# A change to a kernel

A Trainium2 kernel in raw Bass. Each change is traced through the code before it is run; then its result is given, and at the end why.

## The inputs

From the reference program:

~~~python
kernel_name = 'mk_decoder_postln_d1_seqx_r4_9ef18f'
~~~

The reference program's inputs, by name, type and shape:

~~~text
x: float32 [16, 128, 256]
ctx_1024: float32 [16, 128, 256]
L0_attn_wq_lin: float32 [256, 256]
L0_attn_bq_lin: float32 [256]
L0_attn_wk_lin: float32 [256, 256]
L0_attn_bk_lin: float32 [256]
L0_attn_wv_lin: float32 [256, 256]
L0_attn_bv_lin: float32 [256]
L0_attn_wq_loc: float32 [256, 256]
L0_attn_bq_loc: float32 [256]
L0_attn_wk_loc: float32 [256, 256]
L0_attn_bk_loc: float32 [256]
L0_attn_wv_loc: float32 [256, 256]
L0_attn_bv_loc: float32 [256]
L0_attn_wo: float32 [256, 256]
L0_attn_bo: float32 [256]
L0_attn_wg1: float32 [768, 256]
L0_attn_bg1: float32 [256]
L0_attn_wg2: float32 [256, 256]
L0_attn_bg2: float32 [256]
L0_attn_rel_bias: float32 [129, 16]
L0_attn_ln_g: float32 [256]
L0_attn_ln_b: float32 [256]
L0_xattn_Wq: float32 [256, 256]
L0_xattn_Wk: float32 [256, 256]
L0_xattn_Wv: float32 [256, 256]
L0_xattn_Wo: float32 [256, 256]
L0_ffn_router_weight: float32 [32, 256]
L0_ffn_router_bias: float32 [32]
L0_ffn_gate_w: float32 [32, 128, 256]
L0_ffn_up_w: float32 [32, 128, 256]
L0_ffn_down_w: float32 [32, 256, 128]
L0_ffn_shared_gate_w: float32 [256, 256]
L0_ffn_shared_up_w: float32 [256, 256]
L0_ffn_shared_down_w: float32 [256, 256]
~~~

## The kernel

This version passes the check below. Parts that the changes do not touch are left out, as marked.

~~~python
from contextlib import ExitStack
import concourse.bass as bass
import numpy as np
from concourse import mybir
F32 = mybir.dt.float32
F16 = mybir.dt.float16
BF16 = mybir.dt.bfloat16
ALU = mybir.AluOpType
ACT = mybir.ActivationFunctionType
AX_X = mybir.AxisListType.X
U32 = mybir.dt.uint32
P = 128
D = 256
KT = D // P
NB = 16
# ... lines 16 to 25 left out
EI = 128
EW = 6 * EI
PIECES = ((0, 1, 2), (3, 4))
NCH = NB // 2
FIRST_SH = 17
# ... lines 31 to 43 left out
NEG = -1e30
# ... lines 45 to 51 left out
C_SG, C_SU, C_SD = 1024, 1280, 1536
# ... lines 53 to 55 left out
FRONT_WORDS = 28 * D + 4 * VROW
# ... lines 57 to 63 left out
W_PIECES = [(0, c * WCHUNK, WCHUNK) for c in (*FIRST_PIECES, *range(NPROJ, W1COLS // WCHUNK))] + [(1, c, 228) for c in range(0, W2COLS, 228)]
# ... lines 65 to 68 left out
def wait(eng, sem, value):
    if not isinstance(value, int) or value > 0:
        eng.wait_ge(sem, value)
def live(n, count=NB):
# ... lines 73 to 75 left out
def unrolled(lag, step, count=NB):
    for i in range(count + lag):
        step(i, i % 2, i // 2)
class Turns:
    def __init__(self, orders, lags, reads, emptied, counts={}, every={}):
        self.orders, self.lags, self.reads, self.emptied, self.counts, self.every = orders, lags, reads, emptied, counts, every
    def wait(self, pe, use, n):
        i = n + self.lags[use]
        for order in self.orders:
            k = order.index(use) if use in order else 0
            while use in order and i + k // len(order) >= 0:
                k -= 1
                prev = order[k % len(order)]
                tile = i + k // len(order) - self.lags[prev]
                each = self.every.get(prev, 1)
                if 0 <= tile < self.counts.get(prev, NB) and (tile + 1) % each == 0:
                    pe.wait_ge(self.emptied[prev], self.reads.get(prev, 1) * (tile + 1) // each)
                    break
def decoder_kernel(nc, x, ctx_t, wcat, vecs, rowvecs, rel_bias, consts, masks, experts, rbias_d, out):
    es = ExitStack()
    with es:
        def sb(name, shape, dt=F32, st=es):
            return st.enter_context(nc.sbuf_tensor(name, shape, dt))
        stage_sems = []
        def sem(name):
            stage_sems.append(nc.alloc_semaphore(name=name))
            return stage_sems[-1]
        banks = [es.enter_context(nc.psum_tensor(f"bank{i}", [P, 512], F32)) for i in range(8)]
# ... lines 104 to 118 left out
        front = sb("front", [P, FRONT_WORDS], F16)
# ... lines 120 to 142 left out
        front_filled = {u: sem(f"xps_{u}") for u in ("XT", "XPQ", "XPK", "XPV")}
        front_emptied = {u: sem(f"xrd_{u}") for u in ("XT", "XPQ", "XPK", "XPV")}
# ... lines 145 to 158 left out
        with ExitStack() as st:
# ... lines 160 to 221 left out
            LAGS = {"PJ3": 3, "P0": 4, "PJ4": 2, "P1": 4, "KV0": 4, "KV1": 4, "PJ1": 3, "TT": 5, "WO": 7, "S0": 3, "S1": 3, "S2": 3,
                    "S3": 3, "Z2": 6, "P2": 4, "PJ2": 2, "PJ5": 2, "T": 0, "P3": 4, "Z1": 5, "NUM": 4}
            ORDERS = [["PJ4", "S3"],
# ... lines 225 to 255 left out
            with nc.Block() as block:
                @block.sync
                def _(sp):
                    def piece(c):
                        t, col, width = W_PIECES[c]
# ... lines 261 to 290 left out
                def _(pool):
# ... lines 292 to 304 left out
                    def low_part(c):
                        t, col, width = W_PIECES[c]
# ... lines 307 to 426 left out
                def _(act):
                    def high_part(c):
                        t, col, width = W_PIECES[c]
                        act.wait_ge(w_in[c % WB], 16 * (c // WB + 1))
                        act.activation(w_parts[0][t][:, :, col:col + width], wst[:, c % WB, :, 0:width], ACT.Copy).then_inc(w_hi_done, 1)
                    for c in range(3):
                        t, col, width = W_PIECES[c]
# ... lines 434 to 482 left out
                    def exps(n, g):
                        if live(n):
                            act.wait_ge(sc_part[g], (GH - 1) * (n + 1))
                            act.wait_ge(sc_rd[g], n + 1)
                            for j in range(GH):
                                done = act.activation(sc[:, g, j], sc[:, g, j], ACT.Exp, bias=mn[:, n % 2, g, j:j + 1], scale=-1.0)
# ... lines 489 to 602 left out
                def _(dve):
                    def low_part(c):
                        t, col, width = W_PIECES[c]
# ... lines 606 to 674 left out
                    def maxes(n, g):
                        if live(n):
# ... lines 677 to 680 left out
                            for j in range(GH):
                                dve.tensor_tensor_reduce(
                                    out=sc[:, g, j], in0=sc_bank[g][:, j * P:(j + 1) * P], in1=rel[:, g, j],
                                    scale=-1.0, scalar=-NEG, op0=ALU.add, op1=ALU.min, accum_out=mn[:, n % 2, g, j:j + 1]
# ... lines 685 to 743 left out
                            dve.scalar_tensor_tensor(xk_lo[:, n, :, b], front_room["XPK"][:, 0:D].rearrange("p (k t) -> p k t", k=KT), par[:, b:b + 1],
                                                     xk_hi[:, n, :, b], ALU.mult, ALU.subtract).then_inc(front_emptied["XPK"], 1)
# ... lines 746 to 786 left out
                def _(pe):
# ... lines 788 to 790 left out
                    def scores(n):
                        if live(n):
# ... lines 793 to 797 left out
                            for m in range(KT):
                                for t, (qq, kk) in enumerate(((q_hi, k_hi), (q_hi, k_lo), (q_lo, k_hi))):
                                    for j in range(NG):
                                        r = slice(32 * j, 32 * j + 32)
                                        done = pe.matmul(sc_bank[j][:, m * 2 * P:(m + 1) * 2 * P], qq[r, s, m],
# ... lines 803 to 887 left out
                    def gate1(n):
                        if live(n):
# ... lines 890 to 894 left out
                            for m in range(KT):
                                t = 0
                                for w, hp in ((w_hi, 0), (w_lo, 0), (w_hi, 1)):
                                    for k in range(6):
                                        part = (lwT_hi, lwT_lo)[hp][:, s, k] if k < 4 else hT[:, n, hp, k - 4]
                                        col = C_WG1 + (k // 2) * D + m * P
# ... lines 901 to 947 left out
                    W, C = (w2_hi, w2_lo), (c_hi, c_lo)
# ... lines 949 to 1007 left out
        c.sem, c.banks, c.x_rows, c.y_rows = sem, banks, x_rows, y_rows
        c.xs, c.xT, c.w_hi, c.w_lo = xs, hT, w2_hi, w2_lo
# ... lines 1010 to 1015 left out
        c.front_filled, c.front_emptied, c.front = front_filled, front_emptied, front
# ... lines 1017 to 1019 left out
        c.count = sb("count", [P, NE])
        c.pad_block, c.padded = pad_block, padded
        c.scattered = [sem(f"scattered{k}") for k in range(RR)]
        c.fill_row, c.fill_r, c.filled = sb("fill_row", [P, NE], U32), sem("fill_r"), [sem(f"filled{k}") for k in range(PAD_GROUPS)]
# ... lines 1024 to 1026 left out
def chain(eng, sem, per, n):
    done = [0]
    def link(instruction):
        done[0] += 1
        instruction.then_inc(sem, 1)
        eng.wait_ge(sem, per * n + done[0])
        assert done[0] <= per
# ... lines 1034 to 1036 left out
def cross_attention(nc, c, ctx_t, experts, consts, rbias_d, out):
    sem, banks, xs, w_hi, w_lo, ident, par, neghalf = c.sem, c.banks, c.xs, c.w_hi, c.w_lo, c.ident, c.par, c.neghalf
# ... lines 1039 to 1041 left out
    x1, x1T, cst, c_hi, c_lo = c.x1, c.x1T, c.cst, c.c_hi, c.c_lo
    xq_hi, xq_lo, xk_hi, xk_lo, xv, xv_heads = c.xq_hi, c.xq_lo, c.xk_hi, c.xk_lo, c.xv, c.xv_heads
    shared = c
# ... lines 1045 to 1053 stand in the diff
        xmv = s2("xmv", [P, 2, 2])
        xvar = s2("xvar", [P, 2, 1])
        xrstd = s2("xrstd", [P, 2, 1])
        xshift = s2("xshift", [P, 2, 1])
# ... lines 1058 to 1081 stand in the diff
            return room[u][:, 0:D].rearrange("p (k t) -> p k t", k=KT)
        def of_heads(u):
            return room[u][:, 0:D].rearrange("p (h d) -> p h d", h=NH)
# ... lines 1085 to 1127 left out
        with ExitStack() as until_tiles:
            def s2u(name, shape, dt=F32):
                return until_tiles.enter_context(nc.sbuf_tensor(name, shape, dt))
# ... lines 1131 to 1135 left out
        layer = expert_layer(nc, c, st, consts, out)
# ... lines 1137 to 1143 left out
        def pad_rows(eng, kind, first, end):
            eng.wait_ge(shared.fill_r, 1)
            eng.wait_ge(shared.padded, 32)
            _, rows = nc.values_load_multi_w_load_instructions(
                shared.fill_row[0:1, first:end], engines=[kind], min_val=0, max_val=NE * CAP - P,
                skip_runtime_bounds_check_because="an expert's rows start at a multiple of CAP and are at most CAP - P")
            for e, v in enumerate(rows, first):
                eng.dma_start(shared.x_rows[bass.ds(v, P), :].rearrange("(a b) w -> a (b w)", a=PAD_PARTS),
                              shared.pad_block.rearrange("(a b) w -> a (b w)", a=PAD_PARTS)).then_inc(shared.filled[e * PAD_GROUPS // NE], 16)
        with nc.Block() as block:
            @block.sync
            def _(sp):
# ... lines 1156 to 1163 left out
                def spread_rows(n):
                    if live(n):
                        q = n % RR
                        sp.wait_ge(xhl_lo, n + 1)
                        wait(sp, shared.scattered[q], 16 * TOPK * (n // RR))
                        sp.dma_start(rows4[:, q, :, 0:D], xhl[:, n % 4].bitcast(U32).rearrange("p s d -> p (s d)").unsqueeze(1).to_broadcast([P, TOPK, D])
                                     ).then_inc(spread[q], 16)
                for i in range(NB + 7):
                    context(i + 1)
                    spread_rows(i - 7)
# ... lines 1174 to 1180 stand in the diff
                for t, v in ((gsum[:, :, NGRP:], PAD), (grep[:], PAD), (cand[:, :, NE:], PAD), (crep[:], PAD)):
                    pool.memset(t, v).then_inc(ones_set, 1)
                def c_low(n):
                    if FRONT <= n < NB:
                        pool.wait_ge(chi_r, n + 1)
                        wait(pool, filled["XPK"], n - 1)
                        wait(pool, filled["XPV"], n - 1)
                        pool.tensor_tensor(c_lo[:, n % 2], cst[:, n % 2], c_hi[:, n % 2], ALU.subtract).then_inc(clo_r, 1)
                def we_low(n):
                    if live(n):
                        k = 0
                        for j, piece in enumerate(PIECES[k]):
                            pool.wait_ge(we_hi_done[k], len(PIECES[k]) * n + j + 1)
                            pool.tensor_tensor(pair(shared.we_lo, piece, n), arrived(piece), pair(shared.we_hi, piece, n), ALU.subtract
                                               ).then_inc(we_lo_done[k], 1)
                def pow_(n):
                    if live(n):
# ... lines 1198 to 1200 left out
                        pool.tensor_scalar(xvar[:, s], xmv[:, s, 1:2], LN_EPS, None, ALU.add).then_inc(xln_var, 1)
# ... lines 1202 to 1204 left out
                        pool.tensor_scalar(xshift[:, s], xmv[:, s, 0:1], xrstd[:, s], -1.0, ALU.mult, ALU.mult).then_inc(xln_shift, 1)
                def xhl_low(n):
                    if live(n):
                        pool.wait_ge(xhl_hi, n + 1)
                        pool.tensor_tensor(xhl[:, n % 4, 1], xs[:, n], xhl[:, n % 4, 0], ALU.subtract).then_inc(xhl_lo, 1)
# ... lines 1210 to 1233 left out
            def _(act):
# ... lines 1235 to 1266 left out
                def minT_(n):
                    if live(n):
# ... lines 1269 to 1271 left out
                        act.activation(minT[:], room["MT"][:].bitcast(BF16)[:, 0:P], ACT.Copy).then_inc(emptied["MT"], 1)
                def exps(n, g):
                    if live(n):
                        act.wait_ge(xscT_ps[g], n + 1)
                        wait(act, xpv_ps, 4 * n - 2 + 2 * (g // 2))
                        act.activation(pT[:, g], scT_bank[g][:].rearrange("p (h q) -> p h q", h=GH), ACT.Exp, scale=-1.0).then_inc(xp_r[g], 1)
                def oT_(n):
                    if live(n):
                        act.wait_ge(xpv_ps, 4 * (n + 1))
                        wait(act, xo_ps, n)
                        act.activation(oT[:], room["OT"][:], ACT.Copy).then_inc(emptied["OT"], 1)
                def aT_high(n):
                    if live(n):
                        act.wait_ge(filled["XT2"], n + 1)
                        wait(act, filled["XWO"], n - 1)
                        act.activation(aT[:, n % 2, 0], features("XT2"), ACT.Copy).then_inc(aThi_r, 1)
                def x2(n):
                    if live(n):
                        s = n % 2
                        act.wait_ge(xln_shift, n + 1)
                        act.activation(xs[:, n], room["XWO"][:, 0:D], ACT.Identity, scale=xrstd[:, s], bias=xshift[:, s]).then_inc(x2_ready, 1)
                def xhl_high(n):
                    if live(n):
                        act.wait_ge(x2_ready, n + 1)
                        wait(act, filled["TX"], n - 3)
                        wait(act, spread[(n - 4) % RR], 16 * ((n - 4) // RR + 1))
                        act.activation(xhl[:, n % 4, 0], xs[:, n], ACT.Copy).then_inc(xhl_hi, 1)
                def x2T_(n):
                    if live(n):
                        act.wait_ge(filled["TX"], n + 1)
                        act.activation(shared.xT[:, n], flipped("TX"), ACT.Copy).then_inc(emptied["TX"], 1)
                def logits_exp(n):
                    if live(n):
# ... lines 1305 to 1332 stand in the diff
                    exps(i - 3, 0)
                    exps(i - 3, 1)
                    exps(i - 3, 2)
# ... lines 1336 to 1343 stand in the diff
                dve.wait_ge(rc_in, 64)
                dve.wait_ge(ones_set, 4)
                dve.tensor_copy(shared.count[:], shared.first[:]).then_inc(count_set, 1)
# ... lines 1347 to 1352 left out
                def min_parts(n):
                    if live(n):
# ... lines 1355 to 1359 left out
                        dve.tensor_tensor(min_hl[:, :, GH:2 * GH], mnx[:, n % 2], min_hl[:, :, 0:GH], ALU.subtract).then_inc(min_lo_r, 1)
                def xk_low(n):
                    if FRONT <= n < NB:
                        wait(dve, xscT_ps[NG - 1], n - 1)
                        dve.wait_ge(xkhi_r, 2 * (n + 1))
                        for b in range(2):
                            dve.scalar_tensor_tensor(xk_lo[:, n % 2, :, b], features("XPK"), par[:, b:b + 1], xk_hi[:, n % 2, :, b],
                                                     ALU.mult, ALU.subtract).then_inc(emptied["XPK"], 1)
                def xq_low(n):
                    if FRONT <= n < NB:
                        dve.wait_ge(xqhi_r, n + 1)
                        dve.scalar_tensor_tensor(xq_lo[:, n % 2], features("XPQ"), -QK_SCALE, xq_hi[:, n % 2], ALU.mult, ALU.subtract
                                                 ).then_inc(emptied["XPQ"], 1)
                def x1T_low(n):
                    if FRONT_X <= n < NB:
                        dve.wait_ge(x1hi_r, n + 1)
                        dve.tensor_tensor(x1T[:, n % 2, 1], features("XT"), x1T[:, n % 2, 0], ALU.subtract).then_inc(emptied["XT"], 1)
# ... lines 1377 to 1379 left out
                        dve.tensor_tensor(aT[:, n % 2, 1], features("XT2"), aT[:, n % 2, 0], ALU.subtract).then_inc(emptied["XT2"], 1)
# ... lines 1381 to 1398 left out
                def st(n):
                    if live(n):
                        s = n % 2
                        dve.wait_ge(filled["XWO"], n + 1)
                        wait(dve, xln_mv, n - 1)
                        dve.bn_stats(xstats[:, s], room["XWO"][:, 0:D]).then_inc(xln_stat, 1)
                        dve.wait_ge(xln_stat, n + 1)
                        wait(dve, x2_ready, n - 1)
                        dve.bn_aggr(xmv[:, s], xstats[:, s]).then_inc(xln_mv, 1)
# ... lines 1408 to 1452 left out
                def weights(n):
                    if pair_done(n):
                        link = chain(dve, weight_step, WEIGHT_STEPS, n // 2)
                        dve.wait_ge(mask_step, MASK_STEPS * (n // 2 + 1))
                        link(dve.scalar_tensor_tensor(wraw[:], cout[:, :, 0:NE], TAKEN, score[:], ALU.is_equal, ALU.mult))
                        link(dve.tensor_reduce(wsum[:], wraw[:], AX_X, ALU.add))
                        link(dve.tensor_scalar(wsum[:], wsum[:], 1e-20, None, ALU.add))
                        link(dve.reciprocal(winv[:], wsum[:]))
                        link(dve.scalar_tensor_tensor(wt[:], wraw[:], ROUTE_SCALE, winv[:].unsqueeze(2).to_broadcast([P, 2, NE]), ALU.mult, ALU.mult))
                def places(n):
                    if pair_done(n):
                        link = chain(dve, place_step, PLACE_STEPS, n // 2)
                        dve.wait_ge(filled["CN"], n // 2 + 1)
                        link(dve.tensor_tensor(slots[:], room["CN"][:, 0:2 * NE].rearrange("p (s e) -> p s e", s=2),
                                               shared.count[:].unsqueeze(1).to_broadcast([P, 2, NE]), ALU.add))
                        dve.tensor_tensor(shared.count[:], room["CN"][:, 2 * NE:3 * NE], shared.count[:], ALU.add).then_inc(emptied["CN"], 1)
                        link(dve.tensor_tensor(ykey[:], slots[:], selc[:], ALU.mult))
                        dve.wait_ge(emptied["CN"], n // 2 + 1)
                def slots_(n):
                    if pair_done(n):
# ... lines 1473 to 1476 left out
                        dve.tensor_scalar(slot_ix[:, n - 1:n + 1], y8[:, :, 0:TOPK], -1.0, None, ALU.add).then_inc(slot_step, 1)
                        for b in (n - 1, n):
                            wait(dve, shared.scattered[b % RR], 16 * TOPK * (b // RR))
                            dve.tensor_copy(rows4[:, b % RR, :, D:D + 1], dest_f[:, b].unsqueeze(2)).then_inc(slot_step, 1)
                def payload(n):
                    if pair_done(n):
# ... lines 1483 to 1485 left out
                        dve.wait_ge(pay_step, start + 1)
                        dve.tensor_tensor(wpick[:], wpick[:], wt[:].unsqueeze(2).to_broadcast([P, 2, TOPK, NE]), ALU.mult).then_inc(pay_step, 1)
# ... lines 1488 to 1510 stand in the diff
                    mins(i - 3, 3)
# ... lines 1512 to 1525 stand in the diff
                    groups(i - 6)
# ... lines 1527 to 1533 stand in the diff
                        layer.count_tiles(dve)
                    if i == NB + 8:
                        layer.add_up_tiles(dve)
                    if i == NB + 9:
                        layer.tables(dve)
                layer.on_vector(dve)
            @block.tensor
            def _(pe):
                pe.wait_ge(shared.front_set, 4)
                pe.wait_ge(rc_in, 64)
                pe.wait_ge(shared.id16_r, 1)
                pe.wait_ge(shared.idb_r, 3 + GH)
                W = (w_hi, w_lo)
                C = (c_hi, c_lo)
                def products(u, lhs, rhs, tiles, width, first=True):
                    for m in range(tiles):
                        t = 0
                        for x_, y_ in ((0, 0), (0, 1), (1, 0)):
                            for k in range(KT):
                                last = pe.matmul(room[u][:, m * width:(m + 1) * width], lhs(x_, k, m), rhs(y_, k, m),
                                                 start=first and t == 0, stop=t == 5)
                                t += 1
                    last.then_inc(filled[u], 1)
                def flip(u, source):
                    for part in range(2):
                        for k in range(KT):
                            last = pe.transpose(flipped(u)[:, part, k], source[:, part, k * P:(k + 1) * P], shared.ident16[:])
                    last.then_inc(filled[u], 1)
                def x1_T(n):
                    if FRONT_X <= n < NB:
                        wait_turn(pe, "XT", n)
# ... lines 1565 to 1583 left out
                def scores(n, groups):
                    if live(n):
# ... lines 1586 to 1590 left out
                        for m in range(KT):
                            for t, (qq, kk) in enumerate(PRODUCTS):
                                for j in groups:
                                    r = slice(32 * j, 32 * j + 32)
                                    done = pe.matmul(sc_bank[j][:, m * 2 * P:(m + 1) * 2 * P], qq[r, s, m],
                                                     kk[r, s, m].rearrange("p b t -> p (b t)"), start=t == 0, stop=t == 2)
                                    if m == KT - 1 and t == 2:
                                        done.then_inc(xsc_ps[j], 1)
# ... lines 1599 to 1603 left out
                def scores_T(n, groups):
                    if live(n):
# ... lines 1606 to 1609 left out
                        for m in range(KT):
                            for b in range(2):
                                at = slice((2 * m + b) * P, (2 * m + b + 1) * P)
                                for t, (qq, kk) in enumerate(PRODUCTS):
# ... lines 1614 to 1616 left out
                                for j in groups:
                                    r = slice(32 * j, 32 * j + 32)
                                    done = pe.matmul(scT_bank[j][:, at], pick_min[r, 2 * m + b], minT[r], start=False, stop=True)
                                    if m == KT - 1 and b == 1:
                                        done.then_inc(xscT_ps[j], 1)
                def weighted(n, g, m):
                    if live(n):
                        if m == 0:
                            pe.wait_ge(xp_r[g], n + 1)
                            pe.wait_ge(xp_r[g + 1], n + 1)
# ... lines 1627 to 1632 stand in the diff
                            last = pe.matmul(room["OT"][VW * k:VW * (k + 1), r * P:(r + 1) * P],
                                             xv[:, n % 2, (4 * r + k) * (HD + 1):(4 * r + k) * (HD + 1) + VW], pT[:, j, 2 * m + b],
                                             start=True, stop=True)
                        last.then_inc(xpv_ps, 1)
                def heads_back(n):
                    if live(n):
                        pe.wait_ge(emptied["OT"], n + 1)
                        wait(pe, xpv_rd, n)
                        for r in range(4):
                            last = pe.transpose(o_bank[:, r * P:(r + 1) * P], oT[:, r * P:(r + 1) * P], ident[:])
                        last.then_inc(xo_ps, 1)
# ... lines 1644 to 1649 stand in the diff
                        last.then_inc(filled["XT2"], 1)
                def out_proj(n):
                    if live(n):
                        wait_turn(pe, "XWO", n)
                        pe.wait_ge(emptied["XT2"], n + 1)
                        pe.matmul(room["XWO"][:, 0:D], ident[:], xs[:, n], start=True, stop=False)
                        products("XWO", lambda s, k, m: aT[:, n % 2, s, k], lambda s, k, m: W[s][:, k, C_XO:C_XO + D], 1, D, first=False)
                def x2_T(n):
                    if live(n):
                        wait_turn(pe, "TX", n)
                        pe.wait_ge(xhl_lo, n + 1)
                        flip("TX", xhl[:, n % 4])
                def logits(n):
                    if live(n):
                        wait_turn(pe, "LG", n)
                        pe.wait_ge(emptied["TX"], n + 1)
                        t = 0
                        for x_, y_ in ((0, 0), (0, 1), (1, 0)):
                            for k in range(KT):
                                last = pe.matmul(room["LG"][:, 0:NE], shared.xT[:, n, x_, k], W[y_][:, k, C_RT:C_RT + NE], start=t == 0, stop=t == 5)
                                t += 1
                        last.then_inc(filled["LG"], 1)
                def counts(n):
                    if pair_done(n):
                        wait_turn(pe, "CN", n)
                        pe.wait_ge(mask_step, MASK_STEPS * (n // 2 + 1))
                        CN = room["CN"]
                        for at, parts in ((0, ((shared.tri16, 0),)), (NE, ((shared.tri16, 1), (shared.ones16, 0))), (2 * NE, ((shared.ones16, 0), (shared.ones16, 1)))):
# ... lines 1678 to 1701 stand in the diff
                    k_proj(i - 2)
                    weighted(i - 4, 0, 0)
# ... lines 1704 to 1712 left out
                    counts(i - 7)
                    scores_T(i - 3, (0, 1))
# ... lines 1715 to 1725 stand in the diff
                    pe.wait_ge(we_lo_done[k], len(PIECES[k]) * NB)
                layer.on_tensor(pe, lambda bank: bank is room["SD"] and pe.wait_ge(emptied["SD"], NCH))
def expert_layer(nc, c, st, consts, out):
    sem, banks, xs, W, ident, neghalf = c.sem, c.banks, c.xs, (c.w_hi, c.w_lo), c.ident, c.neghalf
    E = (c.we_hi, c.we_lo)
    U = 6
# ... lines 1732 to 1740 left out
    def s3(name, shape, dt=F32):
        return st.enter_context(nc.sbuf_tensor(name, shape, dt))
# ... lines 1743 to 1750 left out
    after = s3("after", [P, NE])
# ... lines 1752 to 1758 left out
    with ExitStack() as before_tail:
        def s3t(name, shape, dt=F32):
            return before_tail.enter_context(nc.sbuf_tensor(name, shape, dt))
# ... lines 1762 to 1790 left out
    GT_BANK = [b[:].bitcast(F16)[:, 0:2 * D].rearrange("p (s k t) -> p s k t", s=2, k=KT) for b in banks[5:8]]
    TR_BANK = [b[:, D:D + P] for b in banks[5:8]]
    GU_BANK, DN_BANK = banks[0:3], banks[3:5]
# ... lines 1794 to 1796 left out
    ix_r = sem("ix_r")
# ... lines 1798 to 1804 left out
    def on_sync(sp, read_up_to, pad_rows):
        for q in range(RR):
            sp.wait_ge(c.scattered[q], 16 * TOPK * len(range(q, NB, RR)))
        sp.wait_ge(c.padded, 32)
        rows = [e * CAP for e in range(NE)]
        for n in range(NT):
            if n in LATE_PADS:
                pad_rows(*LATE_PADS[n])
            if n < NE and n % (NE // PAD_GROUPS) == 0:
                sp.wait_ge(c.filled[n * PAD_GROUPS // NE], 16 * NE // PAD_GROUPS)
            if n == NE:
                sp.wait_ge(tab_ready, 2)
            if n >= NE and n % REGS == 0:
                _, rows = nc.values_load_multi_w_load_instructions(
                    tile_row[0:1, n - NE:n - NE + REGS], engines=[mybir.EngineType.SP], min_val=0, max_val=NE * CAP,
                    skip_runtime_bounds_check_because="the table's rows are at most NE * CAP")
            if n < G:
                read_up_to((4 * RW * (n + 1) - 1) // (2 * 2 * KT * P))
            if by_expert(n - G):
                sp.wait_ge(yo_r, n - G + 1)
            elif by_table(n - G):
                sp.wait_ge(eh_r, n - G + 1)
                sp.wait_ge(ix_r, n - G + 1)
            sp.dma_start(xg[:, n % G], c.x_rows[bass.ds(rows[n % REGS] if n >= NE else rows[n], P), :]).then_inc(gathered[n % G], 16)
        for q in range(YO):
            sp.wait_ge(stored[q], 16 * len(range(q, NT, YO)))
        for n in range(NB):
            wait(sp, ya_r, n - YS + 1)
            wait(sp, yb_r, n - YS + 1)
            sp.dma_start(yg[:, n % YS], c.y_rows[n * P * TOPK:(n + 1) * P * TOPK, :].rearrange("(p k) d -> p (k d)", k=TOPK)
                         ).then_inc(y_in[n % YS], 16)
        for p in range(4):
# ... lines 1837 to 1844 stand in the diff
            n = i
            if live(n):
                pool.wait_ge(y_in[n % YS], 16 * (n // YS + 1))
                wait(pool, ysum_ps, n - 1)
                pool.tensor_tensor(ya[:, n % 2], yg[:, n % YS, 0:D], yg[:, n % YS, D:2 * D], ALU.add).then_inc(ya_r, 1)
# ... lines 1850 to 1855 left out
    def on_scalar(act):
        def tile(i, s, h):
            n = i - L_GT
            if live(n, NT):
# ... lines 1860 to 1863 left out
                act.activation(gT[:, n % U], GT_BANK[n % len(GT_BANK)], ACT.Copy).then_inc(gt_r, 1)
            for n in due(i, L_HI):
                wait(act, dn_ps, n - U + 1)
                if by_expert(n):
                    act.wait_ge(eh_r, n + 1)
                    act.activation(eh_hi[:, n % U], eh[:, n % U], ACT.Copy).then_inc(ehhi_r, 1)
                else:
                    act.wait_ge(tr_ps, n - NE + 1)
                    act.wait_ge(gt_ps, min(n + L_TR + 1, NT))
                    act.activation(eh_hi[:, n % U], TR_BANK[(n + L_TR) % len(TR_BANK)], ACT.Copy).then_inc(ehhi_r, 1)
# ... lines 1874 to 1917 left out
    def on_vector(dve):
# ... lines 1919 to 1952 left out
        def final(i, p, h):
# ... lines 1954 to 1959 left out
            if live(n):
# ... lines 1961 to 1969 left out
                dve.tensor_scalar(fvar[:, q], fmv[:, n % 4, 1:2], LN_EPS, None, ALU.add).then_inc(f_var, 1)
            n = i - 2
            if live(n):
                dve.wait_ge(f_rstd, n + 1)
                wait(dve, fin_r, n - 3)
                dve.tensor_scalar(fshift[:, n % 4], fmv[:, n % 4, 0:1], frstd[:, n % 4], -1.0, ALU.mult, ALU.mult).then_inc(fshift_r, 1)
        unrolled(2, final)
    def on_tensor(pe, shared_done):
        def products(o, lhs, rhs, tiles, width):
            for m in range(tiles):
                t = 0
                for x_, y_ in ((0, 0), (0, 1), (1, 0)):
                    for k in range(KT):
                        done = pe.matmul(o[:, m * width:(m + 1) * width], lhs(x_, k, m), rhs(y_, k, m),
                                         start=t == 0, stop=t == 5)
                        t += 1
            return done
        owners = [e * EI for e in range(NE)]
        def tile(i, s, h):
# ... lines 1989 to 1992 left out
            if live(n, NT):
                if n == NE:
                    pe.wait_ge(tab_ready, 2)
                if n >= NE and n % REGS == 0:
                    _, values = nc.values_load_multi_w_load_instructions(
                        tile_e[0:1, n - NE:n - NE + REGS], engines=[mybir.EngineType.PE], min_val=0, max_val=(NE - 1) * EI,
                        skip_runtime_bounds_check_because="the table's values are at most (NE - 1) * EI")
# ... lines 2000 to 2005 stand in the diff
                             ).then_inc(gu_ps, 1)
                else:
                    t = 0
                    for x_, y_ in ((0, 0), (1, 0), (0, 1)):
                        for k in range(KT):
                            done = pe.matmul(GU_BANK[n % len(GU_BANK)][:, 0:2 * EI].rearrange("p (m w) -> p m w", m=2), gT[:, n % U, x_, k],
                                             E[y_][k][:, :, bass.ds(e, EI)], start=t == 0, stop=t == 5)
                            t += 1
                    done.then_inc(gu_ps, 1)
            wait(pe, gt_r, min(i - len(GT_BANK) + 1, NT))
# ... lines 2016 to 2019 left out
                pe.wait_ge(eh_r, n + 1)
                pe.transpose(TR_BANK[i % len(TR_BANK)], eh[:, n % U], ident[:]).then_inc(tr_ps, 1)
# ... lines 2022 to 2029 stand in the diff
                                            c.ident16[:])
                done.then_inc(gt_ps, 1)
            for n in due(i, L_DN):
                e = owners[n]
                H = (eh_hi, eh_lo)
# ... lines 2035 to 2038 left out
                for t, (x_, y_) in enumerate(((0, 0), (1, 0), (0, 1))):
                    done = pe.matmul(DN_BANK[n % 2][:, 0:D].rearrange("p (h w) -> p h w", h=2), H[x_][:, n % U], E[y_][KT][:, :, bass.ds(e, EI)],
                                     start=t == 0, stop=t == 2)
                done.then_inc(dn_ps, 1)
# ... lines 2043 to 2050 left out
    layer = Shared()
    layer.on_sync, layer.on_gpsimd, layer.on_scalar, layer.on_vector, layer.on_tensor = on_sync, on_gpsimd, on_scalar, on_vector, on_tensor
    layer.count_tiles, layer.add_up_tiles, layer.tables = count_tiles, add_up_tiles, tables
    return layer
# ... lines 2055 to 2095 left out
~~~

## The check

Each version is built for the chip and then run in the instruction-level simulator with its race detector on. The run must end, and the outputs must be finite and agree with the reference within bounds. A version can fail by a data race, a semaphore race, a deadlock, NaN or inf, wrong values, a read of memory that it has not written, or a refusal by the build. The simulator fills memory that was never written with NaN and refuses most reads of bytes that still belong to an earlier tile. The race detector takes semaphore waits and drains, with what follows from them, as order. Queue order serves between TensorE's matmuls and transposes, except in the row-tile case below; on another engine it does not order a compute instruction's write after an earlier compute instruction's read, whatever the distance. It also counts as data races, when nothing orders them, two engines on one PSUM bank and 32-partition quadrant, reads included; two matmuls from different row tiles of one tiling mode into one bank and quadrant; and two Pool instructions in which different Q7 cores both read or both write the same 16 partitions, the cores being counted from each operand's start partition. A wait on an engine's compute instruction covers its earlier compute instructions. Most reads of SBUF or PSUM bytes last written under another tensor's name are refused, padding included.

## Change 1, to the kernel above

~~~diff
--- before.py
+++ after.py
@@ -1045,9 +1045,9 @@
     with ExitStack() as st:
         def s2(name, shape, dt=F32):
             return st.enter_context(nc.sbuf_tensor(name, shape, dt))
-        shid = c.front[:, 0:4 * D].bitcast(F32).rearrange("p (b k t) -> p b k t", b=2, k=KT)
-        sh_hi = c.front[:, 4 * D:6 * D].rearrange("p (b k t) -> p b k t", b=2, k=KT)
-        sh_lo = c.front[:, 6 * D:8 * D].rearrange("p (b k t) -> p b k t", b=2, k=KT)
+        shid = c.front[:, 0:4 * D].bitcast(F32)
+        sh_hi = c.front[:, 4 * D:6 * D].rearrange("p (k b t) -> p k b t", b=2, k=KT)
+        sh_lo = c.front[:, 6 * D:8 * D].rearrange("p (k b t) -> p k b t", b=2, k=KT)
         mnx = s2("mnx", [P, 2, NG, GH])
         rsx = s2("rsx", [P, 2, NH])
         xstats = s2("xstats", [P, 2, 6])
@@ -1058,24 +1058,24 @@
         o_bank, shared_banks = banks[4], banks[0:4] + banks[5:8]
         o_heads = o_bank[:].rearrange("p (h d) -> p h d", h=NH)
         LAGS = {"XT": 0, "XPQ": 2, "XPK": 2, "XPV": 3, "S0": 3, "S1": 3, "S2": 3, "S3": 3, "MT": 3, "T0": 3, "T1": 3, "T2": 3, "T3": 3,
-                "OT": 4, "XT2": 5, "XWO": 5, "TX": 6, "LG": 6, "CN": 7, "GU0": FIRST_SH, "GU1": FIRST_SH, "SD": FIRST_SH + 1}
+                "OT": 4, "XT2": 5, "XWO": 5, "TX": 6, "LG": 6, "CN": 7, "SD": FIRST_SH + 1}
         ORDERS = [["S0", "TX", "LG", "T0"],
-                  ["S1", "XT2", "T1", "GU1"],
-                  ["S2", "XPV", "T2"],
+                  ["S1", "XT2", "T1"],
+                  ["S2", "XPV", "T2", "SD"],
                   ["S3", "MT", "T3"],
-                  ["OT", "GU0"],
+                  ["OT"],
                   ["XPQ", "CN", "XWO"],
-                  ["XPK", "XT", "SD"]]
+                  ["XPK", "XT"]]
         room = {u: shared_banks[[u in order for order in ORDERS].index(True)] for u in LAGS}
         sc_bank, scT_bank = [room[f"S{g}"] for g in range(NG)], [room[f"T{g}"] for g in range(NG)]
         x2_ready = sem("x2_ready")
         assert all(room[u] is bank for u, bank in (("XPQ", banks[6]), ("XPK", banks[7]), ("XPV", banks[2])))
         filled = {u: c.front_filled[u] if u in c.front_filled else sem(f"xps_{u}") for u in LAGS}
         emptied = {u: x2_ready if u == "XWO" else c.front_emptied[u] if u in c.front_emptied else sem(f"xrd_{u}") for u in LAGS}
-        wait_turn = Turns(ORDERS, LAGS, {"XPK": 2, "GU0": 2, "GU1": 2}, emptied, {"GU0": NCH, "GU1": NCH, "SD": NCH}, {"CN": 2}).wait
+        wait_turn = Turns(ORDERS, LAGS, {"XPK": 2}, emptied, {"SD": NCH}, {"CN": 2}).wait
+        gate_ps, up_ps, tanh_r, gate_rd, up_rd = sem("gate_ps"), sem("up_ps"), sem("tanh_r"), sem("gate_rd"), sem("up_rd")
         shhi_r, shlo_r = sem("shhi_r"), sem("shlo_r")
-        def gate_up(b, j):
-            return room[f"GU{b}"][:, j * D:(j + 1) * D].rearrange("p (k t) -> p k t", k=KT)
+        GATE_BANK, UP_BANK = (room["OT"], room["S1"]), (room["XPK"], room["S3"])
         def flipped(u):
             return room[u][:].bitcast(F16)[:, 0:2 * D].rearrange("p (s k t) -> p s k t", s=2, k=KT)
         def features(u):
@@ -1174,7 +1174,7 @@
                     expert(i - 5, 1)
                     expert(i - 2, 0)
                 pad_rows(sp, mybir.EngineType.SP, 0, 16)
-                layer.on_sync(sp, lambda batch: sp.wait_ge(filled["GU1"], min(batch, NB - 1) // 2 + 1),
+                layer.on_sync(sp, lambda batch: sp.wait_ge(up_ps, min(batch, NB - 1) // 2 + 1),
                               lambda first, end: pad_rows(sp, mybir.EngineType.SP, first, end))
             @block.gpsimd
             def _(pool):
@@ -1305,28 +1305,28 @@
                         act.wait_ge(filled["LG"], n + 1)
                         wait(act, score_step, SCORE_STEPS * (n // 2 - 1) + 1)
                         act.activation(rt_e[:, n % 2], room["LG"][:, 0:NE], ACT.Exp, scale=-1.0).then_inc(emptied["LG"], 1)
-                def sh_gate(n, b):
+                def sh_gate(n):
                     if live(n, NCH):
-                        act.wait_ge(filled[f"GU{b}"], n + 1)
+                        act.wait_ge(gate_ps, n + 1)
                         wait(act, shlo_r, n)
-                        act.activation(shid[:, b], gate_up(b, 0), ACT.Silu).then_inc(emptied[f"GU{b}"], 1)
+                        act.activation(shid, GATE_BANK[n % 2][:], ACT.Tanh, scale=0.5).then_inc(tanh_r, 1)
                 def sh_high(n):
                     if live(n, NCH):
-                        act.wait_ge(emptied["GU0"], 2 * (n + 1))
-                        act.wait_ge(emptied["GU1"], 2 * (n + 1))
+                        act.wait_ge(up_rd, n + 1)
                         wait(act, filled["SD"], n)
-                        act.activation(sh_hi[:], shid[:], ACT.Copy).then_inc(shhi_r, 1)
+                        act.activation(sh_hi[:].rearrange("p k b t -> p (k b t)"), shid, ACT.Copy).then_inc(shhi_r, 1)
                 for i in range(NB + 11):
-                    sh_high(i - FIRST_SH - 1)
                     we_high(i - 4, 0)
                     x2(i - 6)
                     xhl_high(i - 6)
+                    sh_gate(i - FIRST_SH - 1)
                     xk_high(i - 2)
                     xq_high(i - 2)
                     minT_(i - 3)
                     x2T_(i - 6)
                     aT_high(i - 5)
                     logits_exp(i - 6)
+                    sh_high(i - FIRST_SH - 1)
                     xv_(i - 3)
                     c_high(i - 1)
                     we_high(i - 6, 1)
@@ -1336,8 +1336,6 @@
                     exps(i - 3, 3)
                     x1T_high(i)
                     oT_(i - 4)
-                    sh_gate(i - FIRST_SH, 0)
-                    sh_gate(i - FIRST_SH, 1)
                 layer.on_scalar(act)
             @block.vector
             def _(dve):
@@ -1488,23 +1486,28 @@
                         dve.wait_ge(pay_step, start + 2)
                         for s, b in ((0, n - 1), (1, n)):
                             dve.tensor_reduce(rows4[:, b % RR].bitcast(F32)[:, :, D + 1], wpick[:, s], AX_X, ALU.add).then_inc(pay_step, 1)
-                def sh_mult(n, b):
+                def sh_mult(n):
                     if live(n, NCH):
-                        dve.wait_ge(emptied[f"GU{b}"], 2 * n + 1)
-                        dve.tensor_tensor(shid[:, b], gate_up(b, 1), shid[:, b], ALU.mult).then_inc(emptied[f"GU{b}"], 1)
+                        dve.wait_ge(tanh_r, n + 1)
+                        dve.scalar_tensor_tensor(shid, shid, 1.0, GATE_BANK[n % 2][:], ALU.add, ALU.mult).then_inc(gate_rd, 1)
+                        dve.wait_ge(up_ps, n + 1)
+                        dve.wait_ge(gate_rd, n + 1)
+                        dve.scalar_tensor_tensor(shid, shid, 0.5, UP_BANK[n % 2][:], ALU.mult, ALU.mult).then_inc(up_rd, 1)
                 def sh_low(n):
                     if live(n, NCH):
                         dve.wait_ge(shhi_r, n + 1)
                         wait(dve, filled["SD"], n)
-                        dve.tensor_tensor(sh_lo[:], shid[:], sh_hi[:], ALU.subtract).then_inc(shlo_r, 1)
+                        dve.tensor_tensor(sh_lo[:].rearrange("p k b t -> p (k b t)"), shid, sh_hi[:].rearrange("p k b t -> p (k b t)"), ALU.subtract
+                                          ).then_inc(shlo_r, 1)
                 def sh_add(n):
                     if live(n, NCH):
                         dve.wait_ge(filled["SD"], n + 1)
                         dve.tensor_tensor(xs[:, 2 * n:2 * n + 2], room["SD"][:].rearrange("p (b d) -> p b d", b=2), xs[:, 2 * n:2 * n + 2], ALU.add
                                           ).then_inc(emptied["SD"], 1)
                 for i in range(NB + 11):
-                    sh_mult(i - FIRST_SH - 1, 0)
-                    sh_mult(i - FIRST_SH - 1, 1)
+                    late = i > NB + 2
+                    if not late:
+                        sh_mult(i - FIRST_SH - 1)
                     mins(i - 3, 0)
                     mins(i - 3, 1)
                     mins(i - 3, 2)
@@ -1512,14 +1515,20 @@
                     rsx_(i - 5)
                     min_parts(i - 3)
                     ao_(i - 5)
+                    if late:
+                        sh_mult(i - FIRST_SH - 1)
                     xk_low(i - 2)
                     xq_low(i - 2)
                     aT_low(i - 5)
+                    if late:
+                        sh_low(i - FIRST_SH - 1)
+                        st(i - 5)
                     weights(i - 7)
                     places(i - 7)
                     if i == NB + 6:
                         dve.tensor_scalar(shared.fill_row[:], shared.count[:], -1.0, None, ALU.add).then_inc(shared.fill_r, 1)
-                    sh_low(i - FIRST_SH - 1)
+                    if not late:
+                        sh_low(i - FIRST_SH - 1)
                     slots_(i - 7)
                     payload(i - 7)
                     scores_(i - 6)
@@ -1527,7 +1536,8 @@
                     picks(i - 6)
                     chosen(i - 6)
                     we_low(i - 6)
-                    st(i - 5)
+                    if not late:
+                        st(i - 5)
                     x1T_low(i)
                     sh_add(i - FIRST_SH - 1)
                     if i == NB + 7:
@@ -1627,6 +1637,8 @@
                         if g == 0 and m == 0:
                             pe.wait_ge(emptied["XPV"], n + 1)
                             wait_turn(pe, "OT", n)
+                            if n == FIRST_SH - 3:
+                                pe.wait_ge(gate_rd, 1)
                         r = 2 * m + g // 2
                         for k in range(4):
                             j, b = g + k // 2, k % 2
@@ -1644,6 +1656,8 @@
                 def ao_T(n):
                     if live(n):
                         wait_turn(pe, "XT2", n)
+                        if n == FIRST_SH - 3:
+                            pe.wait_ge(gate_rd, 2)
                         pe.wait_ge(xpv_rd, n + 1)
                         for k in range(KT):
                             last = pe.transpose(features("XT2")[:, k], ao[:, n % 2, k * P:(k + 1) * P], ident[:])
@@ -1678,24 +1692,33 @@
                             for t, (sums, b) in enumerate(parts):
                                 done = pe.matmul(CN[:, at:at + NE], sums[:], selc[:, b], start=t == 0, stop=t == len(parts) - 1)
                         done.then_inc(filled["CN"], 1)
-                def sh_in(n, b):
+                def sh_in(n):
                     if live(n, NCH):
-                        wait_turn(pe, f"GU{b}", n)
-                        for j, col in enumerate((C_SG, C_SU)):
+                        if n % 2 == 0:
+                            pe.wait_ge(emptied["OT"], min(n + FIRST_SH - 3, NB))
+                            pe.wait_ge(emptied["XPK"], 2 * NB)
+                        else:
+                            pe.wait_ge(emptied["T1"], NB)
+                            pe.wait_ge(emptied["T3"], NB)
+                            pe.wait_ge(emptied["XT2"], min(n + FIRST_SH - 4, NB))
+                        wait(pe, gate_rd, n - 1)
+                        wait(pe, up_rd, n - 1)
+                        for bank, col, ps in ((GATE_BANK[n % 2], C_SG, gate_ps), (UP_BANK[n % 2], C_SU, up_ps)):
                             for m in range(KT):
                                 t = 0
                                 for x_, y_ in ((0, 0), (1, 0), (0, 1)):
                                     for k in range(KT):
-                                        done = pe.matmul(gate_up(b, j)[:, m], W[x_][:, k, col + m * P:col + (m + 1) * P], shared.xT[:, 2 * n + b, y_, k],
+                                        done = pe.matmul(bank[:, m * 2 * P:(m + 1) * 2 * P].rearrange("p (b t) -> p b t", b=2),
+                                                         W[x_][:, k, col + m * P:col + (m + 1) * P], shared.xT[:, 2 * n:2 * n + 2, y_, k],
                                                          start=t == 0, stop=t == 5)
                                         t += 1
-                        done.then_inc(filled[f"GU{b}"], 1)
+                            done.then_inc(ps, 1)
                 def sh_out(n):
                     if live(n, NCH):
                         H = (sh_hi, sh_lo)
                         wait_turn(pe, "SD", n)
                         pe.wait_ge(shlo_r, n + 1)
-                        products("SD", lambda s, k, m: H[s][:, m, k], lambda s, k, m: W[s][:, k, C_SD:C_SD + D], 2, D)
+                        products("SD", lambda s, k, m: H[s][:, k, m], lambda s, k, m: W[s][:, k, C_SD:C_SD + D], 2, D)
                 for i in range(NB + 10):
                     scores(i - 3, (0, 1, 2, 3))
                     heads_back(i - 5)
@@ -1715,11 +1738,10 @@
                     scores_T(i - 3, (2, 3))
                     out_proj(i - 5)
                     x1_T(i)
+                    sh_in(i - FIRST_SH)
                     sh_out(i - FIRST_SH - 1)
-                    sh_in(i - FIRST_SH, 0)
-                    sh_in(i - FIRST_SH, 1)
-                for u in ("CN", "LG", "GU0", "GU1"):
-                    pe.wait_ge(emptied[u], {"CN": NB // 2, "LG": NB, "GU0": 2 * NCH, "GU1": 2 * NCH}[u])
+                for done, count in ((emptied["CN"], NB // 2), (emptied["LG"], NB), (gate_rd, NCH), (up_rd, NCH)):
+                    pe.wait_ge(done, count)
                 pe.wait_ge(xpv_rd, NB)
                 for k in range(2):
                     pe.wait_ge(we_hi_done[k], len(PIECES[k]) * NB)
@@ -1837,8 +1859,8 @@
             sp.wait_ge(sent[p], 16 * NB // 4)
     def on_gpsimd(pool):
         for n in range(NT):
+            pool.wait_ge(ix_r, n + 1)
             pool.wait_ge(yo_r, n + 1)
-            pool.wait_ge(ix_r, n + 1)
             pool.indirect_dma_start(c.y_rows, bass.IndirectOffsetOnAxis(ap=ix[:, n % IX], axis=0),
                                     yo[:, n % YO], None, bounds_check=NDEST - 1, oob_is_err=False).then_inc(stored[n % YO], 16)
         def final(i, p, h):
@@ -2000,6 +2022,8 @@
                     owners.extend(values)
                 e = owners[n]
                 pe.wait_ge(gt_r, n + 1)
+                if n < len(GU_BANK):
+                    shared_done(GU_BANK[n])
                 wait(pe, eh_r, n - len(GU_BANK) + 1)
                 if by_expert(n):
                     products(GU_BANK[n % len(GU_BANK)], lambda s_, k, m: E[s_][k][:, m, bass.ds(e, EI)], lambda s_, k, m: gT[:, n % U, s_, k], 2, P
@@ -2022,8 +2046,6 @@
             n = i
             if live(n, NT):
                 pe.wait_ge(gathered[n % G], 16 * (n // G + 1))
-                if n < len(GT_BANK):
-                    shared_done(banks[5 + n])
                 for part in range(2):
                     for k in range(KT):
                         done = pe.transpose(GT_BANK[n % len(GT_BANK)][:, part, k], xg.bitcast(F16)[:, n % G, (part * KT + k) * P:(part * KT + k + 1) * P],
~~~

### Trace

1. Hunks in order.
- shid becomes a flat [P,512] F32 view of c.front; sh_hi and sh_lo are viewed (k b t).
- LAGS and ORDERS drop GU0/GU1, and SD moves from bank 7 to bank 2. Five semaphores are added (gate_ps, up_ps, tanh_r, gate_rd, up_rd) and four GU ones go. GATE_BANK = (OT's bank, S1's bank), UP_BANK = (XPK's, S3's).
- Sync's read_up_to waits on up_ps.
- Scalar: Silu becomes Tanh with scale 0.5; sh_high moves within the trip, and sh_gate moves from the end of one trip to near the start of the next.
- Vector: two scalar_tensor_tensor per chunk; sh_mult, sh_low and st change place when i > 18.
- Tensor: extra gate_rd waits at n == 14 in weighted and ao_T; sh_in takes two batches at once; sh_out swaps its indices; the final waits change.
- Pool swaps two waits. shared_done moves from the GT banks to the GU banks.

2. Bank map. shared_banks is banks 0,1,2,3,5,6,7, so S1/XT2/T1 is bank 1, S2/XPV/T2/SD is 2, S3/MT/T3 is 3, OT is 5, XPQ/CN/XWO is 6 and XPK/XT is 7. The assert on XPQ=6, XPK=7, XPV=2 holds. Gate uses 5 and 1; up uses 7 and 3.

3. Arithmetic and shapes. tanh(g/2), then (shid+1)*g, then (shid*0.5)*up gives g*sigmoid(g)*up, which is silu(g)*up. The matmul output `bank[:, m*2*P:(m+1)*2*P]` is 256 columns as (b t), matching rhs `xT[:, 2*n:2*n+2, y_, k]`, [P,2,128]. Column order is k, b, t, and `H[s][:, k, m]` takes k, then block. c.front[:,0:1024] in F16 is 512 F32 words. Each stt has one PSUM input, within the Trainium skill's PSUM limit for VectorE. Each m group runs to its end before the next start=True, so the bank-wide clearing of bits described on that page loses no open sum.

4. Could sh_in(0) at i=17 hit live data in bank 5? weighted(13) precedes it, and it waits `emptied["OT"]` >= min(14,16)=14, so oT_(13) has read. At i=18 weighted(14) waits gate_rd >= 1, which follows tanh_r >= 1, so both readers are done. weighted(15) at i=19 follows in queue order and waits OT >= 15. sh_in(2) at i=19 asks for OT >= 16. Ordered.

5. Bank 7 at i=17: k_proj(15) precedes, and `wait_ge(emptied["XPK"], 2 * NB)` is 32, two increments a tile. XT tile 15 (i=15) was already awaited by XPK tile 14 at i=16. Nothing else in this loop uses bank 7 afterwards.

6. Bank 1 and bank 3 at i=18, n=1: T1 and T3 >= 16, and scores_T(15) is issued earlier in the trip. The printed exps increments xp_r[g]; what ties it to emptied["T1"] is on lines left out, and Turns already waits on that entry for S1. XT2 >= 14 means aT_low(13) is done. ao_T(14) at i=19 waits gate_rd >= 2 and its own turn; ao_T(15) follows. sh_in(3) at i=20 asks XT2 >= 16. Bank 3's MT and S3 come before T3 in their order, so T3's 16 covers them.

7. Reuse by chunk: sh_in(n) waits gate_rd and up_rd >= n-1, which is chunk n-2 read. For n=7 that is 6, chunk 5. This is the matching parity.

8. Does shid race? sh_gate(n) waits shlo_r >= n, after sh_low(n-1), which itself waited shhi_r >= n, so both readers are done. The second stt waits gate_rd >= n+1 on its own engine, which the Trainium skill's VectorE page requires for a read after write. sh_high waits up_rd; sh_low waits shhi_r. sh_hi and sh_lo wait filled["SD"] >= n for the matmul readers, and sh_hi's overwrite also follows sh_low(n-1) through tanh_r and up_rd. No pair is left open.

9. Deadlock around i=18. Tensor's weighted(14) needs gate_rd 1 from Vector's first item of i=18, which needs sh_gate(0) on Scalar at i=18. In front of that in its trip are we_high(14, 0), x2(12) and xhl_high(12); x2(12) needs st(12), Vector i=17, whose out_proj(12) is issued at i=17 before sh_in(0). sh_in(0) needs oT_(13), Scalar i=17, whose exps(14) need scores_T(14), issued before sh_in(0). The chain descends.

10. i=19, the first late trip. Vector runs ao_(14), then sh_mult(1), aT_low(14), sh_low(1), st(14). Tensor's ao_T(14) needs gate_rd 2, hence sh_gate(1), which needs shlo_r >= 1 from Vector i=18 and st(13) for x2(13). That sh_low(0) needs sh_high(0), behind aT_high(13) and logits_exp(12), whose Tensor work belongs to i=18. out_proj(14) needs aT_low(14), placed before sh_low(1). sh_low(1) needs sh_high(1), behind logits_exp(13), Tensor lag 6 at i=19; the exact line of logits in the trip is left out. sh_in(2) needs oT_(15), after sh_high(1), whose needs (up_rd 2, SD 1) precede. sh_out(1) then needs shlo_r 2. It goes through.

11. i=20: st(15) comes after sh_low(2), which needs SD >= 2, Tensor i=19. i=22: places(15) follows sh_low(4), which needs SD >= 4 from sh_out(3) at i=21. Last chunk: sh_in(7) at i=24, sh_gate, sh_mult and sh_high at 25, sh_out(7) at 25, sh_add(7) at 25, all inside the ranges 26 and 27.

12. SD in bank 2: sh_out(0) at i=18 finds prev T2, tile 15, and waits 16; sh_out(1) walks back over T2, XPV and S2 (tile 16, skipped) to SD tile 0 and waits emptied SD >= 1. S2 never follows SD, since scores(15) opens trip 18.

13. Hand-over to the expert layer: GT/TR banks 5 and 7 and DN bank 3 and GU bank 1 are closed by gate_rd and up_rd >= 8; bank 6 by CN, and x2_ready through the LG chain; bank 4 by xpv_rd. Bank 2 is GU_BANK[2], and `shared_done(GU_BANK[n])` for n=2 waits emptied SD >= 8; `is` compares the same list objects. sh_add(7) does not depend on GU work.

14. Sync's `up_ps` >= batch//2+1: the up group follows the gate group on TensorE, so one wait covers both reads of xT for both batches. The Pool swap keeps both waits.

15. The moved st keeps its waits (xln_stat, xln_mv, x2_ready); XWO's readers still precede CN through x2_ready. One more semaphore net; the total is not printed.

16. Weighing: no fault was met. The riskiest access is sh_in(1)'s gate in bank 1 between XT2 tiles 13 and 14, closed by XT2 >= 14 before and `pe.wait_ge(gate_rd, 2)` after. The next risk is a cycle through the late reordering, which descends on the printed lines. The forecast is a pass.

Verdict before the run: it passes the check (chance of passing: 86 in 100).

### Result

The version deadlocked.

~~~text
DeadlockException: Deadlock detected!
simulate(): machine quiescent with 6 timeline(s) still parked — deadlock:
  Core 0: PE waits for DVE, DVE waits for PE.
  Core 0: PE is stuck at I-18012 (EventSemaphore, just before kernel.py:1669): xrd_CN (Sem160) is 6 and must be >= 7. DVE I-13295 (TensorTensor, kernel.py:1466) would add 1, but comes 11 instructions after I-13276, where DVE is stuck; 1 more instruction would add to it.
  Core 0: DVE is stuck at I-13276 (EventSemaphore, just before kernel.py:1402): xps_XWO (Sem142) is 15 and must be >= 16. PE I-18019 (Matmult, kernel.py:1563) would add 1, but comes 7 instructions after I-18012, where PE is stuck.
  Core 0: SP is stuck at I-8110 (DMACopy, kernel.py:1163): we_lo_done1 (Sem176) is 28 and must be >= 30. DVE I-13314 (TensorTensor, kernel.py:1384) would add 1, but comes 23 instructions after I-13276, where DVE is stuck; 3 more instructions would add to it.
  Core 0: ACT is stuck at I-11001 (Activation, kernel.py:1292): xln_shift (Sem188) is 15 and must be >= 16. PL I-9504 (TensorScalarPtr, kernel.py:1205) would add 1, but comes 3 instructions after I-9499, where PL is stuck.
  Core 0: PL is stuck at I-9499 (EventSemaphore, just before kernel.py:1201): xln_mv (Sem185) is 15 and must be >= 16. DVE I-13280 (BNStatsAggregate, kernel.py:1405) would add 1, but comes 3 instructions after I-13276, where DVE is stuck.
~~~

## Trying a fix

PE stops in `out_proj(15)`, trip 20: `wait_turn(pe, "XWO", n)` finds CN in front of XWO, tile 20 - 7 = 13, and asks `emptied["CN"]` (xrd_CN) for 14 // 2 = 7; it is 6. The seventh increment is in `places(13)`, also Vector's trip 20. The change's late branch puts `st(i - 5)` ahead of `places(i - 7)`, so `st(15)` waits first for `filled["XWO"]` (xps_XWO) >= 16, which `out_proj(15)` supplies. That closes the cycle; Pool, Scalar and Sync wait behind it. Trip 19 escapes because tile 12 ends no pair. A repair can empty CN before `st(15)` waits. Moving `st` just behind `places` does so, keeps both the CN guard and the early `sh_low`, and leaves `st` ahead of the routing work. No other printed place has this inversion.

~~~diff
--- before.py
+++ after.py
@@ -1523,7 +1523,8 @@
                     if late:
                         sh_low(i - FIRST_SH - 1)
-                        st(i - 5)
                     weights(i - 7)
                     places(i - 7)
+                    if late:
+                        st(i - 5)
                     if i == NB + 6:
                         dve.tensor_scalar(shared.fill_row[:], shared.count[:], -1.0, None, ALU.add).then_inc(shared.fill_r, 1)
~~~

In trip 20 `places(13)` needs `counts(13)`, which Tensor issues before `out_proj(15)`, and masks from the previous trip. Its seventh CN increment then frees `out_proj(15)`, and `st(15)` follows. The run already passed `sh_low(2)`. No semaphore, count or space changes, and all waits remain. The remaining risk is a second fault in the last chunks or the hand-over to the expert layer, which the first run never reached; the printed waits there appear ordered. Chance of passing: 88 in 100.

The patched version passed the check.

The run confirms the cure; it was not run on a chip. No wait is added. Given up is `st(15)`'s place ahead of `weights(13)` and `places(13)`. That `weights(13)` must come first too is not shown. The cause's "leaves `st` ahead of the routing work" is false for those two blocks; it holds for `slots_` and what follows. The forecast's "masks from the previous trip" rests on left-out lines of `chosen`.

## Why change 1 failed

Two in-order streams may not each hold, behind its own wait, the increment that the other awaits. The rule comes from the code and the message; the Trainium skill's page on debugging hangs lists an unsatisfiable set of waits as a hang cause, so a chip would hang too. In the first kernel the same bank turn exists, but `st(i - 5)` stood after `places(i - 7)`, which protected it.

The trace in hindsight. Step 11 failed. It took trip 20 with "st(15) comes after sh_low(2), which needs SD >= 2" and stopped at `sh_low`'s wait. It never asked what `st(15)` itself waits for, nor what `out_proj(15)` waits for. It then went on to places(15) at i=22, passing over places(13) in the very trip at issue.

Step 10 named only `aT_low(14)` among the needs of `out_proj(14)`, leaving out `wait_turn(pe, "XWO", n)`. At trip 19 that did no harm: the even CN tile is skipped, and the turn falls on `x2_ready` instead.

Step 15 looked at bank 6 in one direction only, "XWO's readers still precede CN through x2_ready", and not at CN's reader preceding XWO. Its list of `st`'s waits, "(xln_stat, xln_mv, x2_ready)", also leaves out `filled["XWO"]`. Step 16's claim that the late reordering "descends on the printed lines" is therefore false at trip 20.

`Turns.wait`, LAGS, the entry `{"CN": 2}` and the place of `st` ahead of `places` are all printed. Evaluating the XWO turn for n=15 and reading down the Vector loop was enough to find the cycle.

To carry over. When a block with a wait is moved earlier on an in-order engine, evaluate every wait in front of the instruction that it awaits, bank turns included and in every trip parity, and check that no increment needed there comes from a block it now precedes.
